# A change to a kernel

A Trainium2 kernel in raw Bass. Each change is traced through the code before it is run; then its result is given, and at the end why.

## The inputs

From the reference program:

~~~python
kernel_name = 'mk_flamingo_gated_d1_seqx_r4_0a0707'
~~~

The reference program's inputs, by name, type and shape:

~~~text
x: float32 [4, 1024, 256]
ctx_768: float32 [4, 154, 192]
mask_BxS2_bk0: bool [4, 154]
g_xattn: float32 [1]
g_ffn: float32 [1]
L0_xattn_W_q: float32 [256, 512]
L0_xattn_W_k: float32 [192, 512]
L0_xattn_W_v: float32 [192, 512]
L0_xattn_W_o: float32 [512, 256]
L0_xattn_b_o: float32 [256]
L0_ffn_gate_w: float32 [32, 256]
L0_ffn_e_bias: float32 [32]
L0_ffn_up_w: float32 [32, 128, 256]
L0_ffn_down_w: float32 [32, 256, 128]
L0_ffn_shared_up_w: float32 [512, 256]
L0_ffn_shared_down_w: float32 [256, 512]
~~~

## The kernel

This version passes the check below. Parts that the changes do not touch are left out, as marked.

~~~python
from contextlib import ExitStack
import concourse.bass as bass
from concourse import mybir
F32 = mybir.dt.float32
BF16 = mybir.dt.bfloat16
I32 = mybir.dt.int32
U32 = mybir.dt.uint32
U8 = mybir.dt.uint8
ALU = mybir.AluOpType
ACT = mybir.ActivationFunctionType
AX_X = mybir.AxisListType.X
P = 128
EPS = 1e-5
BIG = 3.0e38
RSQRT_MAGIC = 1597463007.0
ROUTED_SCALE = 2.5
N_TOK, D = 4096, 256
NB, J = 4, 154
NH, DH, INNER = 8, 64, 512
KC, MC = D // P, INNER // P
NE, NG, GE, TOPG, TOPK = 32, 8, 4, 4, 6
NT = N_TOK // P
TB = 4
# ... lines 24 to 47 stand in the diff
DONE = [-(-((TOPK * P * t + NE * (P - 1)) // P) // 2) for t in SEG_END[:-1]]
# ... lines 49 to 52 left out
def flamingo_block(nc, x, ctx_t, mask, g_xattn, g_ffn, w_q, w_k, w_v, w_o, b_o, gate_t, e_bias,
# ... lines 54 to 59 left out
    with ExitStack() as ctx:
        def sb(name, shape, dt):
            return ctx.enter_context(nc.sbuf_tensor(name, shape, dt))
        def sem(name):
# ... lines 64 to 73 stand in the diff
        gate_w = sb("gate_w", [P, KC, NE], F32)
        cst = sb("cst", [P, C_ALL], F32)
        ident = cst[:, C_EYE:C_EYE + P]
# ... lines 77 to 87 left out
        ones_bf = sb("ones_bf", [P, P], BF16)
        pad_row = sb("pad_row", [P, ROW], F32)
        st1 = sb("st1", [P, 4, 6], F32)
        mv1 = sb("mv1", [P, NT, 2], F32)
# ... lines 92 to 97 stand in the diff
        x1t = sb("x1t", [P, KC, P], F32)
        x_n2 = sb("x_n2", [P, 8, ROW], F32)
        mid = sb("mid", [P, 12 * ROW + 2 * 1024], F32)
# ... lines 101 to 112 stand in the diff
        h_t = att[:, 1536:2048].rearrange("p (r n) -> p r n", r=2)
        x2t = [a.rearrange("p (c n) -> p c n", c=KC) for a in (
            hid_0[:, 0:1024], hid_0[:, 1024:2048], mid[:, 0:1024], mid[:, 1024:2048], mid[:, 2048:3072],
            mid[:, 12 * ROW:12 * ROW + 1024], mid[:, 12 * ROW + 1024:12 * ROW + 2048], att[:, 2560:3584])]
# ... lines 117 to 123 stand in the diff
        rsum = sb("rsum", [P, 2, NH], F32)
# ... lines 125 to 133 left out
        hot_g = sb("hot_g", [P, TB, TOPG, NG], F32)
# ... lines 135 to 142 stand in the diff
        run_d = sb("run_d", [P, NE], F32)
# ... lines 144 to 165 left out
        exp_i = sb("exp_i", [1, N_TILES], I32)
# ... lines 167 to 175 stand in the diff
        s_wq = sem("query_output_weights_loaded")
        s_const = sem("constants_loaded")
        s_mrow = sem("mask_row_loaded")
        s_sh = sem("shared_weights_loaded")
        s_we = [sem(f"expert_weights_loaded_{i}") for i in range(3)]
# ... lines 181 to 187 stand in the diff
        s_ma = sem("map_saved_by_act")
        s_mv = sem("map_saved_by_dve")
# ... lines 190 to 195 stand in the diff
        s_rs = sem("sum_inverted")
        s_pn = sem("prob_ready")
        s_ptp = sem("prob_t_psum")
        s_pt = sem("prob_t")
        s_av = sem("attn_out_psum")
        s_x1 = sem("residual_ready")
        s_xn2 = sem("normed_2")
        s_x2p = sem("normed_2_t_psum")
        s_x2t = sem("normed_2_t")
# ... lines 205 to 207 left out
        s_dn = sem("shared_out_psum")
# ... lines 209 to 215 stand in the diff
        s_rk = sem("rank_psum")
        s_rkr = sem("rank_taken")
        s_slot = sem("slots_ready")
        s_sca = [sem(f"rows_scattered_{i}") for i in range(2)]
        s_cnt = sem("counts_psum")
        s_til = sem("tiles_ready")
        s_cum = sem("tiles_cumulated_psum")
        s_pst = sem("tile_compare_ready")
# ... lines 224 to 239 left out
        s_pl2 = [sem(f"late_parts_loaded_{i}") for i in range(N_LAST)]
# ... lines 241 to 273 stand in the diff
        for g, (kind, b, n) in enumerate(groups):
            first_of.setdefault((kind, b), g)
            last_of[kind, b] = g
        def saved(eng, g):
            return (g + 2) // 2 if eng == 0 else (g + 1) // 2
        @block.sync
        def _(sp):
# ... lines 281 to 290 left out
            for i, (a, b, tiles) in enumerate(((0, EARLY_1, 16), (EARLY_1, EARLY_2, 24), (EARLY_2, NE, 32))):
                sp.wait_ge(s_av, tiles)
                sp.dma_start(w_exp[:, a:b, :], w_moe[:, a:b, :]).then_inc(s_we[i], 16)
            sp.wait_ge(s_end, 1)
            regs = [[sp.alloc_register(f"sp_row_{i}_{j}") for j in range(4)] for i in range(4)]
            for q in range(NE // 4):
                sp.load(regs[q % 4], end_i[0:1, 4 * q:4 * q + 4])
                for j in range(4):
                    at = sp.snap(regs[q % 4][j], min_val=0, max_val=DUMMY)
                    sp.dma_start(rows[bass.ds(at, P), :], pad_row[:]).then_inc(s_zf, 16)
            for i in range(2):
                sp.wait_ge(s_sca[i], 16 * 24 * 4)
            sp.wait_ge(s_zf, 16 * (NE + 1))
            sp.wait_ge(s_row, 1)
            sp.wait_ge(s_up, 4 * 5)
            def load_rows(p):
# ... lines 307 to 311 left out
                for j in range(2):
                    at = sp.snap(regs[p // 2 % 4][p % 2 * 2 + j], min_val=0, max_val=DUMMY + NE * P)
# ... lines 314 to 324 left out
            for i in range(N_LAST):
                sp.dma_start(sums[:, i, :, :].rearrange("p k d -> p (k d)"), part_tiles[NT - N_LAST + i]).then_inc(s_pl2[i], 16)
            for t in range(PART_LOAD[100], NT - N_LAST):
                store(t)
            sp.wait_ge(s_st, 16 * NT)
# ... lines 330 to 356 stand in the diff
                b = t // TB
                pool.wait_ge(s_slot, b + 1)
                for k in range(TOPK):
# ... lines 360 to 368 stand in the diff
                pool.wait_ge(s_ey[p % 2], p // 2 + 1)
# ... lines 370 to 374 left out
        def _(act):
            A = nc.scalar
            act.dma_start(gates[:, 0:1], g_xattn.partition_broadcast(P)).then_inc(s_const, 16)
            act.dma_start(gates[:, 1:2], g_ffn.partition_broadcast(P)).then_inc(s_const, 16)
            act.dma_start(cst[:], consts).then_inc(s_const, 16)
# ... lines 380 to 421 stand in the diff
                    act.wait_ge(s_av, T)
                n = 256 if g == 2 else 512
                A.activation(prob_t[:, 512 * g:512 * g + n], ps[:, 3 + g % 2, 0:n], ACT.Copy).then_inc(s_pt, 1)
# ... lines 425 to 431 stand in the diff
                A.activation(h, h, ACT.Square).then_inc(s_h, 1)
# ... lines 433 to 442 left out
            def save_x2t(b, j):
                act.wait_ge(s_x2p, 2 * b + j + 1)
                if b == NBLK - 1:
                    act.wait_ge(s_av, NT)
                A.activation(x2t[b][:, :, 256 * j:256 * j + 256].rearrange("p c (t n) -> p c t n", t=2),
                             ps[:, 5 - j, :].rearrange("p (t c n) -> p c t n", t=2, c=KC), ACT.Copy).then_inc(s_x2t, 1)
            def logits_exp(b):
                act.wait_ge(s_lg, b + 1)
# ... lines 451 to 472 stand in the diff
# ... lines 473 to 491 left out
            def save_out(p):
# ... lines 493 to 496 left out
                for j in range(2):
                    ins = A.activation(y_sb[:, p % 4, j * D:(j + 1) * D], ps[:, 6, j * D:(j + 1) * D], ACT.Copy,
                                       scale=pair_w[:, p // 2 % 4, j, 0:1])
                ins.then_inc(s_ey[0], 1)
            def load_parts(t):
                if t in (0, *SEG_END):
                    done = DONE[(0, *SEG_END).index(t)]
# ... lines 504 to 524 left out
            for t in range(NT - N_LAST, NT):
                act.wait_ge(s_fin, t + 1)
                act.dma_start(out_tiles[t], x_all[:, t, :]).then_inc(s_st, 16)
# ... lines 528 to 537 stand in the diff
# ... lines 538 to 549 left out
# ... lines 550 to 597 stand in the diff
                V.tensor_reduce(nmax[:, T % 2, h:h + n], ps[:, q, 0:n * J].rearrange("p (a j) -> p a j", a=n),
                                op=ALU.max, axis=AX_X, negate=True).then_inc(s_max, 1)
            def invert(T):
                dve.wait_ge(s_exp, 3 * T + 3)
                V.reciprocal(rsum[:, T % 2, :], esum[:, T % 2, :]).then_inc(s_rs, 1)
            def residual(T):
                dve.wait_ge(s_av, T + 1)
                V.tensor_tensor(x_all[:, T, :], ps[:, 7, 0:D], x_all[:, T, :], ALU.add).then_inc(s_x1, 1)
                dve.drain()
                V.bn_stats(st2[:], x_all[:, T, :])
                dve.drain()
                V.bn_aggr(mv2[:, T % (2 * TB), :], st2[:])
            def norm_out(b):
# ... lines 611 to 619 stand in the diff
                                    ALU.subtract, ALU.mult).then_inc(s_xn2, 1)
            def add_shared(i, h):
                dve.wait_ge(s_dn, 2 * i + h + 1)
# ... lines 623 to 629 left out
            def router_groups(b):
# ... lines 631 to 700 left out
            def rank_taken(b):
                dve.wait_ge(s_rk, b + 1)
                V.tensor_tensor(slot_e[:], ps[:, 5, 0:P].rearrange("p (t e) -> p t e", t=TB),
                                base_e.unsqueeze(1).broadcast_to([P, TB, NE]), ALU.add).then_inc(s_rkr, 1)
            def router_slots(b):
                V.tensor_reduce(run_d[:], sel[:].rearrange("p t e -> p e t"), op=ALU.add, axis=AX_X)
                dve.drain()
                V.tensor_tensor(live, live, run_d[:], ALU.add)
                V.tensor_tensor(picked[:], hot[:], slot_e[:].unsqueeze(2).broadcast_to([P, TB, TOPK, NE]), ALU.mult)
                dve.drain()
                if TB * (b + 1) in SEG_END[:-1]:
                    seg = SEG_END.index(TB * (b + 1)) + 1
                    V.tensor_copy(run[:, seg * NE:(seg + 1) * NE], live)
# ... lines 714 to 726 stand in the diff
                    norm_in(T + 2)
# ... lines 728 to 746 stand in the diff
            router_slots(6)
# ... lines 748 to 844 left out
            for t in range(NT - N_LAST, NT):
# ... lines 846 to 852 left out
                V.tensor_tensor(x_all[:, t, :], ps[:, t % 4, 0:D], x_all[:, t, :], ALU.add).then_inc(s_fin, 1)
        @block.tensor
        def _(pe):
# ... lines 856 to 888 stand in the diff
                    for c in (2 * n, 2 * n + 1):
                        pairs = [m for m, ch in AV if ch == c]
                        for m in pairs:
                            at = P + c * P - 2 * m * J
# ... lines 893 to 936 stand in the diff
                    if c % 4 == 0:
                        pe.wait_ge(s_pt, 3 * T + c // 4 + 1)
                    ins = M(ps[:, 7, 0:D], prob_t[:, c * P:(c + 1) * P], maps_u[b][:, c, :], start=c == 0, stop=c == NCH - 1)
                ins.then_inc(s_av, 1)
            def normed_2_t(b, j):
                pe.wait_ge(s_xn2, TB * b + 2 * j + 2)
                if j == 1:
                    pe.wait_ge(s_pt, 3 * min(TB * b + 6, NT))
                elif b >= 1:
                    pe.wait_ge(s_rkr, b)
                for i in range(2):
                    T = TB * b + 2 * j + i
                    for c in range(KC):
                        ins = nc.tensor.transpose(ps[:, 5 - j, i * 256 + c * P:i * 256 + (c + 1) * P],
                                                  normed(T)[:, c * P:(c + 1) * P], ident)
                ins.then_inc(s_x2p, 1)
            def logits(b):
                pe.wait_ge(s_x2t, 2 * b + 2)
                for i in range(TB):
                    for c in range(KC):
                        ins = M(ps[:, 5, i * NE:(i + 1) * NE], x2t[b][:, c, i * P:(i + 1) * P], gate_w[:, c, :],
                                start=c == 0, stop=c == KC - 1, skip_group_check=True)
                ins.then_inc(s_lg, 1)
            def ranks(b):
                pe.wait_ge(s_sel, b + 1)
                if b >= 1:
                    pe.wait_ge(s_slot, b)
                o = ps[:, 5, 0:P].rearrange("p (t e) -> p t e", t=TB)
                M(o, tri_bf[:], sel[:], start=True, stop=False, skip_group_check=True)
                M(o, ones_bf[:], live.unsqueeze(1).broadcast_to([P, TB, NE]), start=False, stop=False, skip_group_check=True)
                for i in range(TB - 1):
                    ins = M(o[:, i + 1:TB, :], ones_bf[:], sel[:, i:i + 1, :].broadcast_to([P, TB - 1 - i, NE]),
                            start=False, stop=i == TB - 2, skip_group_check=True)
                ins.then_inc(s_rk, 1)
# ... lines 971 to 980 stand in the diff
                    ins = M(ps[:, s, :], up_sh[:, c, s, :], x2t[i][:, c, :], start=c == 0, stop=c == KC - 1)
                ins.then_inc(s_up, 1)
            def down(i):
# ... lines 984 to 990 stand in the diff
# ... lines 991 to 993 left out
                    ins.then_inc(s_dn, 1)
# ... lines 995 to 1001 left out
            def down_late(t):
                if t % TB == 0:
                    pe.wait_ge(s_h, t + TB)
                if t > TB * GAP:
                    pe.wait_ge(s_acc2, t - TB * GAP)
                for s in range(4):
# ... lines 1008 to 1032 stand in the diff
            normed_2_t(7, 1)
# ... lines 1034 to 1053 left out
            M(ps[:, 5, 256:256 + N_TILES], exp_m[:], inside, start=True, stop=True, skip_group_check=True).then_inc(s_tab, 1)
            for s in range(4):
                up(4, s)
            down(3)
# ... lines 1058 to 1064 stand in the diff
            regs = [[pe.alloc_register(f"pe_exp_{i}_{j}") for j in range(4)] for i in range(2)]
# ... lines 1066 to 1133 left out
def kernel(x, ctx_768, mask_BxS2_bk0, g_xattn, g_ffn, L0_xattn_W_q, L0_xattn_W_k, L0_xattn_W_v, L0_xattn_W_o,
# ... lines 1135 to 1140 left out
    shape = x.shape
    f32 = np.float32
    def by_rows(a, chunks):
        a = np.asarray(a, f32)
# ... lines 1145 to 1150 stand in the diff
    sup = np.asarray(L0_ffn_shared_up_w).reshape(4, P, KC, P).transpose(3, 2, 0, 1).reshape(P, -1)
# ... lines 1152 to 1163 left out
    arrays = {
        "x": x.reshape(-1, D),
# ... lines 1166 to 1172 stand in the diff
        "w_sh": np.concatenate([sup, sdn], axis=1),
# ... lines 1174 to 1186 left out
~~~

## The check

Each version is built for the chip and then run in the instruction-level simulator with its race detector on. The run must end, and the outputs must be finite and agree with the reference within bounds. A version can fail by a data race, a semaphore race, a deadlock, NaN or inf, wrong values, a read of memory that it has not written, or a refusal by the build. The simulator fills memory that was never written with NaN and refuses most reads of bytes that still belong to an earlier tile.

## Change 1, to the kernel above

~~~diff
--- before.py
+++ after.py
@@ -24,24 +24,28 @@
 NBLK = NT // TB
 HJ = NH * J
 NCH = -(-HJ // P)
-BANK_H = (3, 3, 2)
-BANK_0 = (0, 3, 6)
-MAP_HEADS = ([(0, 0), (2, 0), (4, 0)], [(1, 0), (3, 0), (5, 0)], [(6, 0), (6, 1)], [(7, 0), (7, 1)],
-             [(0, 1), (2, 1), (4, 1)], [(1, 1), (3, 1), (5, 1)])
+BANK_H = (3, 2, 3)
+BANK_0 = (0, 3, 5)
+HALVES = ((0, 5), (1, 6), (2, 4), (3, 7))
 REGION = N_TOK + P
 N_TILES = 224
 N_PAIRS = N_TILES // 2
 DUMMY = NE * REGION
 WIN = P + 2 * J + P
-MAP_A, MAP_U = KC * HJ, NCH * D
-MAP = MAP_A + MAP_U
-EARLY_1 = 19
+U_SIZE, K_SIZE = NCH * D, MC * NB * J
+K_AT = NB * U_SIZE
+Q_AT = K_AT + K_SIZE
+PROB_AT = Q_AT + MC * P
+TAIL = NE * 512
+RING_BANKS = (0, 1, 2, 3, 4, 5, 7)
+FIRST_Q = 31
+EARLY_1 = 10
 AV = [(m, c) for m in range(MC) for c in range(NCH) if c * P < (2 * m + 2) * J and (c + 1) * P > 2 * m * J]
 C_EYE, C_IOTA, C_BASE, C_TRI, C_CUM, C_TILE, C_EXP, C_SEG, C_PAD, C_DST = 0, 128, 160, 192, 320, 448, 672, 673, 674, 675
 C_ALL = C_DST + TB * TOPK
 R_ID, R_W, R_TO, R_BASE, ROW = D, D + TOPK, D + 2 * TOPK, D + 3 * TOPK, D + 3 * TOPK + 2
-EARLY_2 = 29
-GAP = 6
+EARLY_2 = 15
+GAP = 7
 NSEG = 4
 ROW_0 = DUMMY - TOPK * N_TOK
 SEG_END = (12, 20, 28, NT)
@@ -64,10 +68,11 @@
             return ctx.enter_context(nc.semaphore(name))
         ps = ctx.enter_context(nc.psum_tensor("ps", [P, 8, 512], F32))
         x_all = sb("x_all", [P, NT, D], F32)
-        big = sb("big", [P, NB * MAP], F32)
-        maps_a = [big[:, b * MAP:b * MAP + MAP_A].rearrange("p (c n) -> p c n", c=KC) for b in range(NB)]
-        maps_u = [big[:, b * MAP + MAP_A:(b + 1) * MAP].rearrange("p (c n) -> p c n", c=NCH) for b in range(NB)]
-        w_exp = big[:, 0:NE * 512].rearrange("p (e n) -> p e n", e=NE)
+        big = sb("big", [P, TAIL + 4 * TB * P + TB * ROW + 560], F32)
+        maps_u = [big[:, b * U_SIZE:(b + 1) * U_SIZE].rearrange("p (c n) -> p c n", c=NCH) for b in range(NB)]
+        k_all = big[:, K_AT:Q_AT].rearrange("p (m n) -> p m n", m=MC)
+        q_t = big[:, Q_AT:PROB_AT].rearrange("p (m n) -> p m n", m=MC)
+        w_exp = big[:, 0:TAIL].rearrange("p (e n) -> p e n", e=NE)
         w_shared = sb("w_shared", [P, 2048], F32)
         up_sh = w_shared[:, 0:1024].rearrange("p (c s n) -> p c s n", c=KC, s=4)
         down_sh = w_shared[:, 1024:2048].rearrange("p (s n) -> p s n", s=4)
@@ -92,6 +97,7 @@
         rstd1 = sb("rstd1", [P, NT], F32)
         nwt = sb("nwt", [P, 3, NT], F32)
         st2 = sb("st2", [P, 6], F32)
+        mask_bf = sb("mask_bf", [P, NB, J], BF16)
         mv2 = sb("mv2", [P, 2 * TB, 2], F32)
         rstd2 = sb("rstd2", [P, TB], F32)
         x_n1 = sb("x_n1", [P, 2, D], F32)
@@ -101,12 +107,12 @@
         ring = mid[:, 0:12 * ROW].rearrange("p (r j d) -> p r j d", r=6, j=2)
         hid = sb("hid", [P, 2, 4, TB * P], F32)
         h_late = hid[:, 1, :, :]
-        h_odd = big[:, NE * 512:NE * 512 + 4 * TB * P].rearrange("p (s n) -> p s n", s=4)
-        h_shared = [h_late, h_odd] * 3 + [h_late] * 2
-        x_n2b = big[:, NE * 512 + 4 * TB * P:NE * 512 + 4 * TB * P + TB * ROW].rearrange("p (t d) -> p t d", t=TB)
+        h_odd = big[:, TAIL:TAIL + 4 * TB * P].rearrange("p (s n) -> p s n", s=4)
+        h_shared = [h_late, h_odd] * 3 + [h_late, h_late]
+        x_n2b = big[:, TAIL + 4 * TB * P:TAIL + 4 * TB * P + TB * ROW].rearrange("p (t d) -> p t d", t=TB)
         hid_0 = hid[:, 0, :, :].rearrange("p s n -> p (s n)")
         att = sb("att", [P, 3 * NCH * P], F32)
-        prob = att[:, 0:2 * NCH * P].rearrange("p (r n) -> p r n", r=2)
+        prob = [att[:, 0:NCH * P], att[:, NCH * P:2 * NCH * P], big[:, PROB_AT:PROB_AT + NCH * P]]
         prob_t = att[:, 2 * NCH * P:3 * NCH * P]
         xt = att[:, 0:1024].rearrange("p (r n) -> p r n", r=2)
         h_tok = att[:, 1024:1536].rearrange("p (r n) -> p r n", r=2)
@@ -117,7 +123,7 @@
         y_sb = hid[:, 0, :, :]
         sums = big[:, 0:N_LAST * TOPK * D].rearrange("p (r k d) -> p r k d", r=N_LAST, k=TOPK)
         parts_sb = [a.rearrange("p (k d) -> p k d", k=TOPK) for a in (
-            big[:, NE * 512:NE * 512 + TOPK * D], big[:, NE * 512 + TOPK * D:NE * 512 + 2 * TOPK * D],
+            big[:, TAIL:TAIL + TOPK * D], big[:, TAIL + TOPK * D:TAIL + 2 * TOPK * D],
             x_n2[:, :, :].rearrange("p t d -> p (t d)")[:, 0:TOPK * D])]
         nmax = sb("nmax", [P, 2, NH], F32)
         esum = sb("esum", [P, 2, NH], F32)
@@ -135,8 +141,7 @@
         masked = sb("masked", [P, TB, NE], F32)
         hot = sb("hot", [P, TB, TOPK, NE], F32)
         picked = sb("picked", [P, TB, TOPK, NE], F32)
-        mask_f = hot[0:1, :, :, :].rearrange("p t k e -> p (t k e)")[:, 0:NB * J].rearrange("p (b j) -> p b j", b=NB)
-        mask_u8 = picked[0:1, :, :, :].rearrange("p t k e -> p (t k e)")[:, 0:NB * J // 4].bitcast(U8).rearrange("p (b j) -> p b j", b=NB)
+        mask_u8 = picked[:, :, :, :].rearrange("p t k e -> p (t k e)")[:, 0:NB * J // 4].bitcast(U8)
         sel = sb("sel", [P, TB, NE], BF16)
         run = sb("run", [P, (NSEG + 1) * NE], BF16)
         live = run[:, NSEG * NE:(NSEG + 1) * NE]
@@ -167,9 +172,8 @@
         end_i = sb("end_i", [1, NE], I32)
         flat = hid[:, :, :, :].rearrange("p a s n -> p (a s n)")
         wk, wv, wq, wo = [flat[:, i * 1024:(i + 1) * 1024].rearrange("p (c n) -> p c n", c=n)
-                          for i, n in enumerate((2, 2, MC, MC))]
+                          for i, n in enumerate((2, 2, KC, MC))]
         ctx_s = prob_t[:, 0:2 * NB * J].rearrange("p (c n) -> p c n", c=2)
-        k_pad = prob[:, :, 0:HJ].rearrange("p b (h j) -> p b h j", h=NH)
         v_pad = mid[:, 0:2 * MC * WIN].rearrange("p (b m w) -> p b m w", b=2, m=MC)
         s_x = [sem(f"x_loaded_{i}") for i in range(4)]
         s_wk = sem("key_value_weights_loaded")
@@ -181,7 +185,6 @@
         s_clr = sem("buffers_cleared")
         s_ready = sem("constants_ready")
         s_tanh = sem("tanh_ready")
-        s_wqc = sem("query_weights_centred")
         s_mask = sem("mask_row_ready")
         s_mfix = sem("maps_completed")
         s_mp = sem("map_psum")
@@ -190,6 +193,8 @@
         s_xn1 = sem("normed_1")
         s_x1p = sem("normed_1_t_psum")
         s_x1t = sem("normed_1_t")
+        s_qp = sem("queries_psum")
+        s_q = sem("queries")
         s_sc = sem("scores_psum")
         s_max = sem("max_ready")
         s_exp = sem("exp_ready")
@@ -209,7 +214,6 @@
         s_acc = sem("shared_added")
         s_dn2 = sem("late_shared_out_psum")
         s_acc2 = sem("late_shared_added")
-        s_spare = sem("spare_rows_cleared")
         s_lg = sem("logits_psum")
         s_le = sem("logits_exp")
         s_sel = sem("selection_ready")
@@ -241,33 +245,20 @@
         s_pp = sem("parts_psum")
         s_fin = sem("tile_finished")
         s_st = sem("output_stored")
+        norm_sets = [x_n2[:, 0:TB, :], x_n2[:, TB:2 * TB, :], x_n2b]
         def normed(t):
-            return x_n2[:, t % 8, :] if t < NT - TB else x_n2b[:, t % TB, :]
+            return norm_sets[t // TB % 3][:, t % TB, :]
         def normed_blk(b):
-            return x_n2[:, TB * (b % 2):TB * (b % 2) + TB, :] if b < NBLK - 1 else x_n2b
+            return norm_sets[b % 3]
         block = ctx.enter_context(nc.Block())
         def map_groups():
-            for b in range(NB):
-                if b == 0:
+            for b in range(0, NB, 2):
+                for kind in "kv":
                     for m in range(MC):
-                        yield "k", 0, m
-                    for m in range(MC):
-                        yield "v", 0, m
-                for n in range(6):
-                    yield "a", b, n
-                if b == 1:
-                    for m in range(MC):
-                        yield "k", 1, m
-                for n in range(5):
-                    yield "u", b, n
-                if b == 1:
-                    for m in range(MC):
-                        yield "v", 1, m
-        def map_dst(b, n):
-            maps = maps_a[b].rearrange("p c (h j) -> p c h j", h=NH)
-            if n in (2, 3):
-                return maps[:, :, 6 + n % 2, :]
-            return maps[:, n // 4, n % 2:6:2, :]
+                        yield kind, b // 2, m
+                for i in range(2):
+                    for n in range(5):
+                        yield "u", b + i, n
         groups = list(map_groups())
         first_of = {}
         last_of = {}
@@ -330,27 +321,23 @@
         @block.gpsimd
         def _(pool):
             nc.gpsimd.memset(v_pad[:, :, :, :], 0.0)
-            nc.gpsimd.memset(prob[:, :, :], 0.0)
+            for r in range(3):
+                nc.gpsimd.memset(prob[r][:, HJ:NCH * P], 0.0)
             nc.gpsimd.memset(pad_row[:], 0.0)
-            nc.gpsimd.memset(x_n2[:, :, R_BASE:ROW], 0.0)
+            for r in range(3):
+                nc.gpsimd.memset(norm_sets[r][:, :, R_BASE:ROW], 0.0)
             nc.gpsimd.memset(skip_m[:], 0.0)
             nc.gpsimd.memset(run[:], 0.0)
-            nc.gpsimd.memset(x_n1[:, :, 0:1], 1.0)
             nc.gpsimd.memset(ones_bf[:], 1.0).then_inc(s_clr, 1)
-            pool.wait_ge(s_mask, 1)
             pool.wait_ge(s_ready, 1)
             for b in range(NB):
-                pool.wait_ge(s_ma, saved(0, last_of["a", b]))
-                pool.wait_ge(s_mv, saved(1, last_of["a", b]))
-                nc.gpsimd.tensor_copy(maps_a[b][0:1, 0, :].rearrange("p (h j) -> p h j", h=NH),
-                                      mask_f[:, b:b + 1, :].broadcast_to([1, NH, J]))
                 pool.wait_ge((s_ma, s_mv)[first_of["u", b] % 2], saved(first_of["u", b] % 2, first_of["u", b]))
                 nc.gpsimd.tensor_tensor(maps_u[b][:, 0, :], maps_u[b][:, 0, :], bias_o[:], ALU.add)
                 nc.gpsimd.tensor_tensor(maps_u[b][0:J - P, 1, :], maps_u[b][0:J - P, 1, :], bias_o[0:J - P, :],
                                         ALU.add).then_inc(s_mfix, 1)
             def normalise(T):
                 pool.wait_ge(s_rs, T + 1)
-                p3 = prob[:, T % 2, 0:HJ].rearrange("p (h j) -> p h j", h=NH)
+                p3 = prob[T % 3][:, 0:HJ].rearrange("p (h j) -> p h j", h=NH)
                 nc.gpsimd.tensor_tensor(p3, p3, rsum[:, T % 2, :].unsqueeze(2).broadcast_to([P, NH, J]),
                                         ALU.mult).then_inc(s_pn, 1)
             def scatter(t):
@@ -360,9 +347,9 @@
                     nc.gpsimd.indirect_dma_start(
                         rows, bass.IndirectOffsetOnAxis(ap=slots[:, t, k:k + 1], axis=0), normed(t), None
                     ).then_inc(s_sca[b % 2], 16)
-            for T in range(NT + 10):
-                if T >= 10:
-                    scatter(T - 10)
+            for T in range(NT + 11):
+                if T >= 11:
+                    scatter(T - 11)
                 if T < NT:
                     normalise(T)
             for p in range(N_PAIRS):
@@ -380,42 +367,48 @@
             act.dma_start(bias_o[:], b_o.partition_broadcast(P)).then_inc(s_const, 16)
             act.dma_start(bias_e[:], e_bias.partition_broadcast(P)).then_inc(s_const, 16)
             act.dma_start(gate_w[:], gate_t).then_inc(s_const, 16)
-            act.dma_start(mask_u8, mask.rearrange("(a b) j -> a b j", a=1)).then_inc(s_mrow, 16)
+            act.dma_start(mask_u8, mask.rearrange("b j -> (b j)").partition_broadcast(P)).then_inc(s_mrow, 16)
             act.wait_ge(s_const, 16 * 6)
             A.activation(tanh_g[:], gates[:], ACT.Tanh).then_inc(s_tanh, 1)
             act.drain()
+            def save_x1t(T):
+                act.wait_ge(s_x1p, T + 1)
+                A.activation(x1t[:, :, :].rearrange("p c n -> p (c n)"), ps[:, 6, 0:256], ACT.Copy).then_inc(s_x1t, 1)
+            def save_q(T):
+                act.wait_ge(s_qp, T + 1)
+                A.activation(q_t[:, :, :].rearrange("p m n -> p (m n)"), ps[:, 6, :], ACT.Copy).then_inc(s_q, 1)
             for g, (kind, b, n) in enumerate(groups):
                 if g % 2:
                     continue
-                bank = g % 8
+                bank = RING_BANKS[g % 7]
                 act.wait_ge(s_mp, g + 1)
-                if kind == "a":
-                    src = ps[:, bank, 0:len(MAP_HEADS[n]) * J].rearrange("p (h j) -> p h j", j=J)
-                    A.activation(map_dst(b, n), src, ACT.Copy, scale=DH ** -0.5).then_inc(s_ma, 1)
+                if g == FIRST_Q + 1:
+                    save_x1t(0)
+                if g == FIRST_Q + 3:
+                    save_q(0)
+                if kind == "k":
+                    A.activation(k_all[:, n, 2 * b * J:2 * (b + 1) * J], ps[:, bank, 0:2 * J], ACT.Copy,
+                                 scale=DH ** -0.5).then_inc(s_ma, 1)
                 elif kind == "u":
                     A.activation(maps_u[b][:, 2 * n:2 * n + 2, :].rearrange("p c n -> p (c n)"), ps[:, bank, :],
                                  ACT.Copy, scale=tanh_g[:, 0:1]).then_inc(s_ma, 1)
                 else:
                     if b == 1:
-                        act.wait_ge(s_mp, last_of["a" if kind == "k" else "u", 1] + 1)
+                        act.wait_ge(s_mp, last_of["u", 1] + 1)
                     for i in range(2):
                         r = slice(i * DH, (i + 1) * DH)
                         src = ps[r, bank, 0:2 * J].rearrange("p (b j) -> p b j", b=2)
-                        dst = k_pad[r, :, 2 * n + i, :] if kind == "k" else v_pad[r, :, n, P + i * J:P + (i + 1) * J]
-                        ins = A.activation(dst, src, ACT.Copy)
+                        ins = A.activation(v_pad[r, :, n, P + i * J:P + (i + 1) * J], src, ACT.Copy)
                     ins.then_inc(s_ma, 1)
             def exps(T, q):
                 act.wait_ge(s_max, 3 * T + q + 1)
-                if q == 0 and T >= 2:
-                    act.wait_ge(s_ptp, 3 * T - 3)
+                if q == 0 and T >= 3:
+                    act.wait_ge(s_ptp, 3 * T - 6)
                 for i in range(BANK_H[q]):
                     h = BANK_0[q] + i
-                    ins = A.activation(prob[:, T % 2, h * J:(h + 1) * J], ps[:, q, i * J:(i + 1) * J], ACT.Exp,
+                    ins = A.activation(prob[T % 3][:, h * J:(h + 1) * J], ps[:, q, i * J:(i + 1) * J], ACT.Exp,
                                        bias=nmax[:, T % 2, h:h + 1], accum_out=esum[:, T % 2, h:h + 1])
                 ins.then_inc(s_exp, 1)
-            def save_x1t(T):
-                act.wait_ge(s_x1p, T + 1)
-                A.activation(x1t[:, :, :].rearrange("p c n -> p (c n)"), ps[:, 6, 0:256], ACT.Copy).then_inc(s_x1t, 1)
             def save_prob_t(T, g):
                 act.wait_ge(s_ptp, 3 * T + g + 1)
                 if g == 0 and T >= 1:
@@ -425,7 +418,7 @@
             def hidden(i, s):
                 act.wait_ge(s_up, 4 * i + s + 1)
                 if s == 0 and i >= 2:
-                    act.wait_ge(s_dn, 2 * (i if i == GAP else i - 1))
+                    act.wait_ge(s_dn, 2 * (i - 1))
                 h = h_shared[i][:, s, :]
                 A.activation(h, ps[:, s, :], ACT.Relu).then_inc(s_relu, 1)
                 act.drain()
@@ -451,22 +444,27 @@
                 if b >= 1:
                     act.wait_ge(s_sel, b)
                 A.activation(exp_l[:, :, :].rearrange("p t e -> p (t e)"), ps[:, 5, 0:P], ACT.Exp, scale=-1.0).then_inc(s_le, 1)
-            save_x1t(0)
-            for T in range(NT + 1):
-                if T % 4 == 3 and T >= 7:
-                    logits_exp((T - 7) // 4)
+            for T in range(NT + 2):
                 if T + 1 < NT:
                     save_x1t(T + 1)
-                if T >= 1:
-                    save_prob_t(T - 1, 0)
-                    save_prob_t(T - 1, 1)
-                    save_prob_t(T - 1, 2)
+                if T >= 2:
+                    save_prob_t(T - 2, 0)
                 if T < NT:
-                    for q in range(3):
-                        exps(T, q)
-                if T % 4 == 2 and T >= 6:
-                    save_x2t((T - 6) // 4, 0)
-                    save_x2t((T - 6) // 4, 1)
+                    exps(T, 0)
+                if T >= 2:
+                    save_prob_t(T - 2, 1)
+                    save_prob_t(T - 2, 2)
+                if T < NT:
+                    exps(T, 1)
+                if T % 4 == 0 and T >= 8:
+                    logits_exp((T - 8) // 4)
+                if T + 1 < NT:
+                    save_q(T + 1)
+                if T < NT:
+                    exps(T, 2)
+                if T % 4 == 3 and T >= 7:
+                    save_x2t((T - 7) // 4, 0)
+                    save_x2t((T - 7) // 4, 1)
             for s in range(4):
                 hidden(0, s)
             save_x2t(7, 0)
@@ -528,10 +526,6 @@
         @block.vector
         def _(dve):
             V = nc.vector
-            dve.wait_ge(s_wq, 32)
-            V.tensor_tensor(wq[:, :, 1:D], wq[:, :, 1:D], wq[:, :, 0:1].broadcast_to([P, MC, D - 1]), ALU.subtract)
-            dve.drain()
-            V.memset(wq[:, :, 0:1], 0.0).then_inc(s_wqc, 1)
             def newton(var, y, a, half, tmp):
                 V.tensor_scalar(a, var, EPS, None, ALU.add)
                 V.tensor_scalar(half, var, EPS, -0.5, ALU.add, ALU.mult)
@@ -550,48 +544,55 @@
             dve.wait_ge(s_const, 16 * 6)
             dve.wait_ge(s_tanh, 1)
             dve.wait_ge(s_mrow, 16)
-            V.tensor_scalar(mask_f, mask_u8, -1.0, BIG, ALU.add, ALU.mult).then_inc(s_mask, 1)
+            V.tensor_scalar(mask_bf[:].rearrange("p b j -> p (b j)"), mask_u8, -1.0, BIG / DH, ALU.add, ALU.mult).then_inc(s_mask, 1)
             V.tensor_copy(tri_bf[:], cst[:, C_TRI:C_TRI + P])
             V.tensor_scalar(bias_o[:], bias_o[:], tanh_g[:, 0:1], None, ALU.mult)
             dve.wait_ge(s_clr, 1)
             V.memset(pad_row[:, R_BASE:R_BASE + 1], 1.0)
             V.tensor_copy(exp_m[:], exp_p.broadcast_to([P, P])).then_inc(s_ready, 1)
-            done = 0
+            def stats(t):
+                dve.wait_ge(s_x[t // 8], 16)
+                for i in range(2):
+                    V.bn_stats(st1[:, t % 4 + i, :], x_all[:, t + i, :])
+                dve.drain()
+                for i in range(2):
+                    V.bn_aggr(mv1[:, t + i, :], st1[:, t % 4 + i, :])
+            def norm_in_scale(t):
+                dve.drain()
+                n = slice(t, t + NT // 2)
+                newton(mv1[:, n, 1], rstd1[:, n], nwt[:, 0, n], nwt[:, 1, n], nwt[:, 2, n])
+            def norm_in(T):
+                if T >= 2:
+                    dve.wait_ge(s_x1p, T - 1)
+                V.tensor_scalar(x_n1[:, T % 2, :], x_all[:, T, :], mv1[:, T, 0:1], rstd1[:, T:T + 1],
+                                ALU.subtract, ALU.mult).then_inc(s_xn1, 1)
             for g, (kind, b, n) in enumerate(groups):
                 if g % 2 == 0:
                     continue
-                bank = g % 8
+                bank = RING_BANKS[g % 7]
                 dve.wait_ge(s_mp, g + 1)
-                if kind == "a":
-                    src = ps[:, bank, 0:len(MAP_HEADS[n]) * J].rearrange("p (h j) -> p h j", j=J)
-                    V.tensor_scalar(map_dst(b, n), src, DH ** -0.5, None, ALU.mult).then_inc(s_mv, 1)
+                if kind == "k":
+                    V.tensor_scalar(k_all[:, n, 2 * b * J:2 * (b + 1) * J], ps[:, bank, 0:2 * J], DH ** -0.5, None,
+                                    ALU.mult).then_inc(s_mv, 1)
                 elif kind == "u":
                     V.tensor_scalar(maps_u[b][:, 2 * n:2 * n + 2, :].rearrange("p c n -> p (c n)"), ps[:, bank, :],
                                     tanh_g[:, 0:1], None, ALU.mult).then_inc(s_mv, 1)
                 else:
                     if b == 1:
-                        dve.wait_ge(s_mp, last_of["a" if kind == "k" else "u", 1] + 1)
+                        dve.wait_ge(s_mp, last_of["u", 1] + 1)
                     for i in range(2):
                         r = slice(i * DH, (i + 1) * DH)
                         src = ps[r, bank, 0:2 * J].rearrange("p (b j) -> p b j", b=2)
-                        dst = k_pad[r, :, 2 * n + i, :] if kind == "k" else v_pad[r, :, n, P + i * J:P + (i + 1) * J]
-                        ins = V.tensor_copy(dst, src)
+                        ins = V.tensor_copy(v_pad[r, :, n, P + i * J:P + (i + 1) * J], src)
                     ins.then_inc(s_mv, 1)
-                if g >= 17 and done < NT:
-                    dve.wait_ge(s_x[done // 8], 16)
-                    for i in range(2):
-                        V.bn_stats(st1[:, done % 4 + i, :], x_all[:, done + i, :])
-                    dve.drain()
-                    for i in range(2):
-                        V.bn_aggr(mv1[:, done + i, :], st1[:, done % 4 + i, :])
-                    done += 2
-            dve.drain()
-            newton(mv1[:, :, 1], rstd1[:], nwt[:, 0, :], nwt[:, 1, :], nwt[:, 2, :])
-            def norm_in(T):
-                if T >= 2:
-                    dve.wait_ge(s_x1p, T - 1)
-                V.tensor_scalar(x_n1[:, T % 2, 1:D], x_all[:, T, 1:D], mv1[:, T, 0:1], rstd1[:, T:T + 1],
-                                ALU.subtract, ALU.mult).then_inc(s_xn1, 1)
+                if g >= 7:
+                    stats(g - 7)
+                if g == 21:
+                    norm_in_scale(0)
+                    norm_in(0)
+                    norm_in(1)
+            stats(NT - 2)
+            norm_in_scale(NT // 2)
             def maxima(T, q):
                 dve.wait_ge(s_sc, 3 * T + q + 1)
                 h, n = BANK_0[q], BANK_H[q]
@@ -611,9 +612,9 @@
                 dve.drain()
                 mv = mv2[:, b % 2 * TB:(b % 2 + 1) * TB, :]
                 newton(mv[:, :, 1], rstd2[:], nwt[:, 0, 0:TB], nwt[:, 1, 0:TB], nwt[:, 2, 0:TB])
-                if 2 <= b < NBLK - 1:
-                    dve.wait_ge(s_x2p, 2 * (b - 1))
-                    dve.wait_ge(s_sca[b % 2], 16 * 24 * (b // 2))
+                if b >= 3:
+                    dve.wait_ge(s_x2p, 2 * (b - 2))
+                    dve.wait_ge(s_sca[(b - 3) % 2], 16 * 24 * ((b - 3) // 2 + 1))
                 for i in range(TB):
                     T = TB * b + i
                     V.tensor_scalar(normed(T)[:, 0:D], x_all[:, T, :], mv[:, i, 0:1], rstd2[:, i:i + 1],
@@ -714,13 +715,11 @@
                 V.tensor_reduce(slot_f[:], picked[:], op=ALU.add, axis=AX_X)
                 dve.drain()
                 V.tensor_copy(slots[:, TB * b:TB * b + TB, :], slot_f[:]).then_inc(s_slot, 1)
-            norm_in(0)
-            norm_in(1)
-            for T in range(NT + 1):
-                if T >= 2:
-                    residual(T - 2)
-                if T % 4 == 1 and T >= 9:
-                    rank_taken((T - 9) // 4)
+            for T in range(NT + 2):
+                if T >= 3:
+                    residual(T - 3)
+                if T % 4 == 2 and T >= 10:
+                    rank_taken((T - 10) // 4)
                 if T < NT:
                     maxima(T, 0)
                 if T + 2 < NT:
@@ -728,19 +727,18 @@
                 if T < NT:
                     maxima(T, 1)
                     maxima(T, 2)
+                if T % 4 == 2 and T >= 10:
+                    router_weights((T - 10) // 4)
+                    router_slots((T - 10) // 4)
+                if T % 4 == 3 and T >= 7:
+                    norm_out((T - 7) // 4)
+                if T % 4 == 0 and T >= 8:
+                    router_groups((T - 8) // 4)
                 if T % 4 == 1 and T >= 9:
-                    router_weights((T - 9) // 4)
-                    router_slots((T - 9) // 4)
-                if T % 4 == 2 and T >= 6:
-                    norm_out((T - 6) // 4)
-                if T % 4 == 3 and T >= 7:
-                    router_groups((T - 7) // 4)
-                if T % 4 == 0 and T >= 8:
-                    router_select((T - 8) // 4)
+                    router_select((T - 9) // 4)
                 if T < NT:
                     invert(T)
             residual(NT - 1)
-            V.memset(x_n2b[:, :, R_BASE:ROW], 0.0).then_inc(s_spare, 1)
             rank_taken(6)
             norm_out(7)
             router_weights(6)
@@ -856,33 +854,34 @@
             M = nc.tensor.matmul
             pe.wait_ge(s_clr, 1)
             pe.wait_ge(s_wk, 16 * 3)
+            def normed_1_t(T):
+                pe.wait_ge(s_xn1, T + 1)
+                if T == 0:
+                    pe.wait_ge(s_ready, 1)
+                else:
+                    pe.wait_ge(s_q, T)
+                for c in range(KC):
+                    ins = nc.tensor.transpose(ps[:, 6, c * P:(c + 1) * P], x_n1[:, T % 2, c * P:(c + 1) * P], ident)
+                ins.then_inc(s_x1p, 1)
+            def queries(T):
+                pe.wait_ge(s_x1t, T + 1)
+                for m in range(MC):
+                    for c in range(KC):
+                        ins = M(ps[:, 6, m * P:(m + 1) * P], wq[:, c, m * P:(m + 1) * P], x1t[:, c, :],
+                                start=c == 0, stop=c == KC - 1, skip_group_check=True)
+                ins.then_inc(s_qp, 1)
             for g, (kind, b, n) in enumerate(groups):
-                bank = g % 8
-                if g >= 8:
-                    pe.wait_ge((s_ma, s_mv)[g % 2], saved(g % 2, g - 8))
+                bank = RING_BANKS[g % 7]
+                if g >= 7:
+                    pe.wait_ge((s_ma, s_mv)[(g - 7) % 2], saved((g - 7) % 2, g - 7))
                 if kind in "kv":
                     w = wk if kind == "k" else wv
                     for c in range(2):
                         ins = M(ps[:, bank, 0:2 * J], w[:, c, n * P:(n + 1) * P], ctx_s[:, c, 2 * b * J:2 * (b + 1) * J],
                                 start=c == 0, stop=c == 1)
-                elif kind == "a":
-                    if n == 0:
-                        pe.wait_ge(s_wqc, 1)
-                        pe.wait_ge(s_ma, saved(0, last_of["k", b // 2]))
-                        pe.wait_ge(s_mv, saved(1, last_of["k", b // 2]))
-                    if n % 2:
-                        continue
-                    if g >= 7:
-                        pe.wait_ge((s_ma, s_mv)[(g + 1) % 2], saved((g + 1) % 2, g - 7))
-                    for i in range(len(MAP_HEADS[n])):
-                        for half in range(2):
-                            h, c = MAP_HEADS[n + half][i]
-                            r = slice(half * DH, (half + 1) * DH)
-                            ins = M(ps[:, (bank + half) % 8, i * J:(i + 1) * J], wq[r, h // 2, c * P:(c + 1) * P],
-                                    k_pad[r, b % 2, h, :], start=True, stop=True, skip_group_check=True)
-                            if half == 0 and i == len(MAP_HEADS[n]) - 1:
-                                ins.then_inc(s_mp, 1)
                 else:
+                    if g == first_of["u", 0]:
+                        pe.wait_ge(s_wq, 32)
                     if n == 0:
                         pe.wait_ge(s_ma, saved(0, last_of["v", b // 2]))
                         pe.wait_ge(s_mv, saved(1, last_of["v", b // 2]))
@@ -893,44 +892,61 @@
                             ins = M(ps[:, bank, c % 2 * D:(c % 2 + 1) * D], v_pad[:, b % 2, m, at:at + P], wo[:, m, :],
                                     start=m == pairs[0], stop=m == pairs[-1], skip_group_check=True)
                 ins.then_inc(s_mp, 1)
+                if g == FIRST_Q:
+                    normed_1_t(0)
+                if g == FIRST_Q + 2:
+                    queries(0)
+            normed_1_t(1)
             pe.wait_ge(s_ma, saved(0, len(groups) - 1))
             pe.wait_ge(s_mv, saved(1, len(groups) - 1))
-            pe.wait_ge(s_ready, 1)
-            def normed_1_t(T):
-                pe.wait_ge(s_xn1, T + 1)
+            pe.wait_ge(s_mask, 1)
+            def bank_free(T, q):
                 if T >= 1:
-                    pe.wait_ge(s_x1t, T)
-                for c in range(KC):
-                    ins = nc.tensor.transpose(ps[:, 6, c * P:(c + 1) * P], x_n1[:, T % 2, c * P:(c + 1) * P], ident)
-                ins.then_inc(s_x1p, 1)
+                    pe.wait_ge(s_exp, 3 * T - 2 + q)
+            def mask_row(b, q):
+                r = slice(DH, 2 * DH) if q == 2 else slice(0, DH)
+                M(ps[:, q, 0:BANK_H[q] * J].rearrange("p (h j) -> p h j", j=J), ones_bf[r, :],
+                  mask_bf[r, b:b + 1, :].broadcast_to([DH, BANK_H[q], J]), start=True, stop=False, skip_group_check=True)
+            def head(b, m, half):
+                h = HALVES[m][half]
+                q = 0 if h < BANK_0[1] else 1 if h < BANK_0[2] else 2
+                r = slice(half * DH, (half + 1) * DH)
+                at = (h - BANK_0[q]) * J
+                return M(ps[:, q, at:at + J], q_t[r, m, :], k_all[r, m, b * J:(b + 1) * J], start=False, stop=True,
+                         skip_group_check=True)
             def scores(T):
                 b = T // (NT // NB)
-                pe.wait_ge(s_x1t, T + 1)
-                if T % (NT // NB) == 0:
-                    pe.wait_ge(s_mfix, b + 1)
-                for q, nh in enumerate(BANK_H):
-                    if T >= 1:
-                        pe.wait_ge(s_exp, 3 * T - 2 + q)
-                    n = slice(BANK_0[q] * J, (BANK_0[q] + nh) * J)
-                    for c in range(KC):
-                        ins = M(ps[:, q, 0:nh * J], x1t[:, c, :], maps_a[b][:, c, n], start=c == 0, stop=c == KC - 1,
-                                skip_group_check=True)
-                    ins.then_inc(s_sc, 1)
-                    if q == 1 and T % 4 == 3 and T >= 7:
-                        logits((T - 7) // 4)
+                pe.wait_ge(s_q, T + 1)
+                bank_free(T, 0)
+                bank_free(T, 2)
+                mask_row(b, 0)
+                mask_row(b, 2)
+                mask_row(b, 1)
+                for m in range(2):
+                    head(b, m, 0)
+                    head(b, m, 1)
+                head(b, 2, 0).then_inc(s_sc, 1)
+                head(b, 2, 1)
+                head(b, 3, 0).then_inc(s_sc, 1)
+                head(b, 3, 1).then_inc(s_sc, 1)
             def probs_t(T, g):
                 if g == 0:
                     pe.wait_ge(s_pn, T + 1)
                     if T >= 1:
                         pe.wait_ge(s_pt, 3 * T)
-                elif g == 2:
+                elif g == 1:
+                    if T >= 7:
+                        pe.wait_ge(s_x2t, 2 * ((T - 3) // TB))
+                else:
                     pe.wait_ge(s_pt, 3 * T + 1)
                 for c in range(4 * g, min(4 * g + 4, NCH)):
                     ins = nc.tensor.transpose(ps[:, (3, 4, 3)[g], c % 4 * P:(c % 4 + 1) * P],
-                                              prob[:, T % 2, c * P:(c + 1) * P], ident)
+                                              prob[T % 3][:, c * P:(c + 1) * P], ident)
                 ins.then_inc(s_ptp, 1)
             def attn_out(T):
                 b = T // (NT // NB)
+                if T % (NT // NB) == 0:
+                    pe.wait_ge(s_mfix, b + 1)
                 if T >= 1:
                     pe.wait_ge(s_x1, T)
                 for c in range(NCH):
@@ -971,10 +987,11 @@
             def up(i, s):
                 if i == 0 and s == 0:
                     pe.wait_ge(s_sh, 16)
-                    pe.wait_ge(s_x2t, 2 * GAP)
                     pe.wait_ge(s_exp, 3 * NT)
                 if i == 0 and s == 3:
                     pe.wait_ge(s_pt, 3 * NT)
+                if s == 0:
+                    pe.wait_ge(s_x2t, 2 * i + 2)
                 if i >= 1:
                     pe.wait_ge(s_relu, 4 * i + s - 3)
                 for c in range(KC):
@@ -984,7 +1001,7 @@
                 pe.wait_ge(s_h, 4 * i + 4)
                 for h in range(2):
                     if i == 0:
-                        pe.wait_ge((s_x1t, s_x1)[h], NT)
+                        pe.wait_ge((s_q, s_x1)[h], NT)
                     else:
                         pe.wait_ge(s_acc, 2 * i - 1 + h)
                     for t in (2 * h, 2 * h + 1):
@@ -1008,25 +1025,30 @@
                     ins = M(ps[:, 5, t % 2 * D:(t % 2 + 1) * D], h_late[:, s, t % TB * P:(t % TB + 1) * P], down_sh[:, s, :],
                             start=s == 0, stop=s == 3, skip_group_check=True)
                 ins.then_inc(s_dn2, 1)
-            normed_1_t(0)
-            for T in range(NT + 1):
+            for T in range(NT + 2):
                 if T < NT:
                     scores(T)
-                else:
+                elif T == NT + 1:
                     for s in range(3):
                         up(0, s)
+                if T >= 2:
+                    probs_t(T - 2, 0)
                 if T + 1 < NT:
-                    normed_1_t(T + 1)
-                if T >= 1:
-                    probs_t(T - 1, 0)
-                    probs_t(T - 1, 1)
-                    probs_t(T - 1, 2)
-                    attn_out(T - 1)
-                if T % 4 == 2 and T >= 6:
-                    normed_2_t((T - 6) // 4, 0)
-                    normed_2_t((T - 6) // 4, 1)
+                    queries(T + 1)
+                if T >= 2:
+                    probs_t(T - 2, 1)
+                    probs_t(T - 2, 2)
                 if T % 4 == 0 and T >= 8:
-                    ranks((T - 8) // 4)
+                    logits((T - 8) // 4)
+                if T >= 2:
+                    attn_out(T - 2)
+                if T + 2 < NT:
+                    normed_1_t(T + 2)
+                if T % 4 == 3 and T >= 7:
+                    normed_2_t((T - 7) // 4, 0)
+                    normed_2_t((T - 7) // 4, 1)
+                if T % 4 == 1 and T >= 9:
+                    ranks((T - 9) // 4)
             up(0, 3)
             normed_2_t(7, 0)
             up(1, 0)
@@ -1058,7 +1080,10 @@
             for s in range(4):
                 up(5, s)
             down(4)
+            for s in range(4):
+                up(6, s)
             down(5)
+            down(6)
             pe.wait_ge(s_row, 1)
             for i in range(3):
                 pe.wait_ge(s_we[i], 16)
@@ -1145,6 +1170,9 @@
         full = np.zeros((chunks * P, a.shape[1]), f32)
         full[:a.shape[0]] = a
         return full.reshape(chunks, P, -1).transpose(1, 0, 2)
+    def by_halves(a):
+        a = np.asarray(a, f32)
+        return a.reshape(a.shape[0], NH, DH)[:, [h for pair in HALVES for h in pair], :].reshape(a.shape[0], -1)
     up, down = np.asarray(L0_ffn_up_w), np.asarray(L0_ffn_down_w)
     ups = up.transpose(2, 0, 1).reshape(KC, P, NE, P).transpose(1, 2, 0, 3).reshape(P, NE, 2 * P)
     downs = down.transpose(2, 0, 1)
@@ -1166,7 +1194,7 @@
         "ctx_t": by_rows(np.asarray(ctx_768).transpose(2, 0, 1).reshape(-1, NB * J), 2),
         "mask": np.asarray(mask_BxS2_bk0),
         "g_xattn": np.asarray(g_xattn), "g_ffn": np.asarray(g_ffn),
-        "w_q": by_rows(np.asarray(L0_xattn_W_q).T, MC), "w_k": by_rows(L0_xattn_W_k, 2),
+        "w_q": by_rows(by_halves(L0_xattn_W_q), KC), "w_k": by_rows(by_halves(L0_xattn_W_k), 2),
         "w_v": by_rows(L0_xattn_W_v, 2), "w_o": by_rows(L0_xattn_W_o, MC),
         "b_o": np.asarray(L0_xattn_b_o), "gate_t": by_rows(np.asarray(L0_ffn_gate_w).T, KC),
         "e_bias": np.asarray(L0_ffn_e_bias),
~~~

### Trace

1. The diff, in its own order.
- Constants: `BANK_H=(3,2,3)`, `HALVES`, a `big` layout of maps_u, `k_all`, `q_t` and a third prob; ring banks without bank 6; EARLY_1/2 = 10/15; GAP 7.
- Buffers: `mask_bf` is new, `prob` has three slots, `x_n2b` becomes norm set 2, `mask_u8` spans all partitions, `k_pad` is gone.
- Semaphores: `s_wqc` and `s_spare` go; `s_qp` and `s_q` come.
- `normed` rotates over three sets.
- Map groups become k, v, u.
- Pool: memsets narrowed, the mask row copy removed, scatter lag 11.
- ACT: saves k, x1t and q; loop of NT+2.
- DVE: query centring removed, stats spread over groups, `norm_out` waits on `s_sca[(b-3)%2]`, schedule shifted.
- PE: `queries`, `mask_row`, row-halved `head`, shifted schedule, up/down(6) earlier.
- Host: `by_halves`.

2. Layout of `big`. U_SIZE=10*256=2560, K_SIZE=4*616=2464, K_AT=10240, Q_AT=12704, PROB_AT=13216, and prob[2] ends at 14496, below TAIL=16384. ROW=276, so the total is 16384+2048+1104+560=20096, which equals the old 4*5024. `w_exp` experts 0..9 cover 5120 floats, exactly maps_u[0] and [1], loaded after s_av 16. Experts 10..14 end at 7680, map 2, after s_av 24. The rest waits for 32, when the last scores, exps, transposes and attn_out are done. This closes.

3. `wq` now lives to the last tile in flat[2048:3072], which is part of `h_late`. Could `hidden(0,s)` overwrite it early? It waits on s_up, and up(0,*) is issued from T=33 on, after queries(31) at T=30. Matmuls finish in order, by the Trainium skill's "TensorE: Matmul & The Clock Gate". x2t[0] and x2t[1] cover only wk and wv, which are finished. Closed.

4. Groups: k0 0-3, v0 4-7, u0 8-12, u1 13-17, k1 18-21, v1 22-25, u2 26-30, u3 31-35. Ring reuse waits for saved(g-7) on the matching engine. At g=31 PE waits s_xn1 1, which DVE gives at g=21; stats(14) has run by then, so tiles 0..15 have statistics. ACT saves x1t at g=32, PE runs queries(0) after g=33, and ACT saves q at g=34. No cycle. After the loop stats(30) completes tiles 30 and 31 before `norm_in_scale(16)`. v1 waits s_mp 18 before overwriting v_pad.

5. Bank 6 and x1t: the transpose for T waits s_q T, queries(T) waits s_x1t T+1, and save_q waits s_qp T+1. Each write follows the last read. x_n1 slot reuse waits s_x1p T-1. These hold for T=0, 15 and 31.

6. Values. The mask row sums 64 copies of -4.6875e36, giving about -3e38, finite even with bf16 rounding. Its start=True clears the bank's bits; heads then add where it wrote, 462 or 308 columns. Natural heads 0-2, 3-4 and 5-7 land in banks 0, 1 and 2, matching exps. `by_halves` permutes W_q and W_k alike, and W_v stays natural as prob does. x_n1 is now written on all 256 columns, so dropping its memset leaves no hole. Prob tails 1232:1280 are cleared in all three slots, and R_BASE columns in all three norm sets.

7. Row tiles. Bank 1 receives head 4 from partitions 64-127 (`head(b, 2, 1)`), then head 3 from partitions 0-63 (`head(b, 3, 0)`), adjacent, with no wait between. The Trainium skill's "PSUM — Partial Sum Buffer" says two TensorE writes from different row tiles into one bank and quadrant can collide. That is a real hazard on silicon. Whether the simulator models overlap within the one PE queue is not shown, so it remains a possible B.

8. Main-loop progress. PE at T=19: scores(19) waits s_exp 57 from exps(18,2); probs_t(17,1) waits s_x2t 2*(14//4)=6, which is save_x2t(2) at ACT T=15; attn_out(17) waits s_x1 17, residual(16), which DVE does first at T=19. normed_1_t(21) waits s_q 21, given by save_q(20) at ACT T=19 after queries(20). No cycle appears.

9. Norm set reuse. Block b reuses the set of block b-3 and waits:
`dve.wait_ge(s_sca[(b - 3) % 2], 16 * 24 * ((b - 3) // 2 + 1))`.
Scatter increments `s_sca[b % 2]` with two semaphores, six DMAs per tile, 24 per block. For b=3 the wait is s_sca[0] >= 384, meant for block 0. Block 2 also increments s_sca[0]. Can its DMAs start before that wait passes?

10. DVE: router_slots(2) runs at T=18 ((18-10)/4=2), giving s_slot 3. norm_out(3) runs at T=19 ((19-7)/4=3). Pool: scatter(8), the first tile of block 2, is at T=19, before normalise(19). It needs normalise(18), hence s_rs 19 from invert(18) at the end of DVE's T=18, and s_slot 3, already given. Nothing in this chain needs norm_out(3). The printed body of scatter has no other wait.

11. Thus six block-2 DMAs may add up to 96 to s_sca[0] while DVE still waits for 384. Does anything earlier confirm block 0? Pool issued it at T=11..14 but never waits for its completion, and no DVE line before norm_out(3) waits on s_sca. So 384 can be reached with part of block 0 still outstanding. The Trainium skill's "DMA: Bandwidth & Descriptors" warns of this sharing: a later DMA's early completions fill the count.

12. Other trips: b=4 waits s_sca[1] >= 384 while block 3 may start at Pool T=23, and norm_out(4) is at DVE T=23. b=6 waits s_sca[0] >= 768 beside block 5? Block 5 is odd; (6-3)%2=1, so it waits s_sca[1] >= 768 with block 5 on the same semaphore. The same fault. Previously the wait named block b-2, whose next same-parity block was b itself, which scatters only after norm_out(b); distance three with two semaphores loses that order.

13. Weighing: the layout, values and progress close. The bank 1 row-tile overlap is possible but depends on modelling within one queue. The unordered increments on s_sca hold on every schedule as a missing order, and are met first at norm_out(3). The forecast is a semaphore race.

Verdict before the run: it fails with a semaphore race (chance of passing: 12 in 100).

### Result

The version failed with a data race.

~~~text
PsumBankConflict: PSUM bank conflict (core 0): PE WRITE(ps) and the earlier PE WRITE(ps) both use PSUM bank 1, partitions 0-31, and nothing orders them: the earlier instruction is PE instruction #99 and engine PE is only synchronized with PE instructions through #94. PSUM collision: two Tensor Engine matmuls from different row tiles (stationary operands at SBUF partitions 0 and 64, tiling mode 64x128) write the same PSUM bank quadrant (partitions 0-127 and 0-127) without ordering. The PE array runs different row tiles of one tiling mode concurrently; on trn2 this is NRT error 1004 (PSUM_COLLISION) at 4 or more fp32 columns per matmul and silently wrong sums at 1-2 columns.
Prior Instruction I-8913 :  PE Matmult out=[dt.float32@ps_set+512:[[4096, 128], [1, 308]]] in=[dt.bfloat16@mask_bf_set:[[616, 64], [0, 2], [1, 154]], dt.bfloat16@ones_bf_set:[[128, 64], [1, 128]]] start_tensor_calc=True stop_tensor_calc=False tile_size=(64, 128) tile_position=(0, 0) 
Current Instruction I-8919 :  PE Matmult out=[dt.float32@ps_set+666:[[4096, 128], [1, 154]]] in=[dt.float32@big_set+1297616:[[20096, 64], [1, 154]], dt.float32@big_set+1299104:[[20096, 64], [1, 128]]] start_tensor_calc=False stop_tensor_calc=True tile_size=(64, 128) tile_position=(64, 0) 
~~~

## Trying a fix

Step 7 found it: #99 is `mask_row(b, 1)` on row tile 0, whose bank 1 `head(b, 2, 1)` then writes from row tile 64. A completion wait or an explicit drain must separate the tiles; three score banks cannot hold two halves of four heads unmixed. Steps 9 to 12's `s_sca` race is mended too.

~~~diff
--- before.py
+++ after.py
@@ -196,4 +196,5 @@
         s_qp = sem("queries_psum")
         s_q = sem("queries")
+        s_half = sem("low_rows_done")
         s_sc = sem("scores_psum")
         s_max = sem("max_ready")
@@ -221,5 +222,5 @@
         s_rkr = sem("rank_taken")
         s_slot = sem("slots_ready")
-        s_sca = [sem(f"rows_scattered_{i}") for i in range(2)]
+        s_sca = [sem(f"rows_scattered_{i}") for i in range(3)]
         s_cnt = sem("counts_psum")
         s_til = sem("tiles_ready")
@@ -290,6 +291,6 @@
                     at = sp.snap(regs[q % 4][j], min_val=0, max_val=DUMMY)
                     sp.dma_start(rows[bass.ds(at, P), :], pad_row[:]).then_inc(s_zf, 16)
-            for i in range(2):
-                sp.wait_ge(s_sca[i], 16 * 24 * 4)
+            for i in range(3):
+                sp.wait_ge(s_sca[i], 16 * 24 * ((NBLK + 2 - i) // 3))
             sp.wait_ge(s_zf, 16 * (NE + 1))
             sp.wait_ge(s_row, 1)
@@ -347,5 +348,5 @@
                     nc.gpsimd.indirect_dma_start(
                         rows, bass.IndirectOffsetOnAxis(ap=slots[:, t, k:k + 1], axis=0), normed(t), None
-                    ).then_inc(s_sca[b % 2], 16)
+                    ).then_inc(s_sca[b % 3], 16)
             for T in range(NT + 11):
                 if T >= 11:
@@ -615,5 +616,5 @@
                 if b >= 3:
                     dve.wait_ge(s_x2p, 2 * (b - 2))
-                    dve.wait_ge(s_sca[(b - 3) % 2], 16 * 24 * ((b - 3) // 2 + 1))
+                    dve.wait_ge(s_sca[b % 3], 16 * 24 * (b // 3))
                 for i in range(TB):
                     T = TB * b + i
@@ -923,10 +924,11 @@
                 mask_row(b, 2)
                 mask_row(b, 1)
+                head(b, 3, 0).then_inc(s_half, 1)
                 for m in range(2):
                     head(b, m, 0)
                     head(b, m, 1)
                 head(b, 2, 0).then_inc(s_sc, 1)
-                head(b, 2, 1)
-                head(b, 3, 0).then_inc(s_sc, 1)
+                pe.wait_ge(s_half, T + 1)
+                head(b, 2, 1).then_inc(s_sc, 1)
                 head(b, 3, 1).then_inc(s_sc, 1)
             def probs_t(T, g):
@@ -936,6 +938,6 @@
                         pe.wait_ge(s_pt, 3 * T)
                 elif g == 1:
-                    if T >= 7:
-                        pe.wait_ge(s_x2t, 2 * ((T - 3) // TB))
+                    if T >= 6:
+                        pe.wait_ge(s_x2t, 2 * ((T - 2) // TB))
                 else:
                     pe.wait_ge(s_pt, 3 * T + 1)
~~~

Head 3 follows its mask on tile 0, and head 4 waits for `s_half`; `s_sc` still counts banks 0, 1, 2. With three `s_sca` semaphores, block b scatters only after `norm_out(b)` waited; SP's totals become 3, 3 and 2 blocks. `probs_t(30, 1)` overwrote bank 4 after waiting for 12, while `save_x2t(6, 1)` gives 14; the new count covers it without a cycle. Left-out uses of `s_sca`, or a slip in the shifted tail, remain the risk. Chance of passing: 77 in 100.

The patched version passed the check.

The run passed, so `s_half` satisfies the check; the patched version was not run on a chip. The patch cures the fault: both low-row writes to bank 1 complete before head 4 writes it. It gives up the overlap of head 4 with head 3, and keeps the split into row halves. Neither the three `s_sca` semaphores nor the raised `s_x2t` count was tested alone, so the pass does not prove that either was needed.

## Why change 1 failed

The deciding rule comes from the message and from the Trainium skill's page "PSUM — Partial Sum Buffer": writes from different row tiles of one tiling mode into one bank and quadrant must be ordered by software. Program order on the PE queue is not enough.

Before the change, the `a` groups sent their two row halves to two banks, `(bank + half) % 8`, and `scores` used all 128 rows, so no bank took writes from two row tiles without a wait between them.

A chip would be harmed: that page measured error 1004 from 4 fp32 columns per matmul up, and these matmuls are far wider.

The trace in hindsight. Step 7 saw the hazard but left it as "a possible B", unsure whether the simulator models overlap within one PE queue. It also named only the head 4 and head 3 pair and missed the earlier one, `mask_row(b, 1)` against head 4.

The kernel before the change gave the clue: its row halves went to two different banks. Step 13 then ranked `s_sca` first, though `scores(0)` issues long before `norm_out(3)` at T=19. The `s_sca` fault of steps 9 to 12 follows from the printed code, if no left-out DVE line waits on `s_sca`: the increments of `scatter(8)`, block 2's first tile, are ordered neither after the wait nor after block 0's increments. No run showed it, and the patched version has three semaphores.

Step 8 accepted the `s_x2t` wait after one trip. For `probs_t(30, 1)` it asks 2*(27//4) = 12, while block 6 in bank 4 needs 14. No `queries` call remains at loop trip 32 to cover it, so a race is likely (not run). The patched version asks 2*(28//4) = 14.

To carry over. When a change gives matmuls different row tiles, list for each PSUM bank the start partition of every writer's operands, bias or mask matmuls included. Wherever two different row tiles of one tiling mode write the same bank and quadrant, require that the first write's completion is waited for before the second, directly or through another engine's semaphore, or that an explicit drain stands between them.
